# Batch loops renumbered from one, with the per-batch semaphores credited with one batch at the start

A Trainium2 kernel in raw Bass, reviewed for correctness before it was run.

## The reference

~~~python
import numpy as np
import jax
import jax.numpy as jnp
def _softmax(x, axis=-1):
    return jax.nn.softmax(x, axis=axis)
def _gelu(x):
    return jax.nn.gelu(x, approximate=True)
def _silu(x):
    return jax.nn.silu(x)
def _sigmoid(x):
    return jax.nn.sigmoid(x)
def _layernorm(x, axis=-1, eps=1e-05):
    m = jnp.mean(x, axis=axis, keepdims=True)
    v = jnp.var(x, axis=axis, keepdims=True)
    return (x - m) / jnp.sqrt(v + eps)
def _scatter_add(tgt, idx, src, axis=0):
    return tgt.at[idx].add(src)
def _segment_sum(src, seg, n):
    return jax.ops.segment_sum(src, seg, n)
kernel_name = 'mk_prb_d1_jaxref_r8_83dc16'
def setup_inputs(seed: int=0):
    np.random.seed(seed)
    _w = jnp.asarray
    def _L0_attn_setup():
        import jax, jax.numpy as jnp
        import numpy as np
        EPS = 1e-06
        def elu1(x):
            return jax.nn.elu(x) + 1.0
        def causal_linear_attention(q, k, v, chunk=128):
            b, h, s, d = q.shape
            sq, sk = (elu1(q), elu1(k))
            nc = s // chunk
            rs = lambda x: x.reshape(b, h, nc, chunk, d).transpose(2, 0, 1, 3, 4)
            sqc, skc, vc = (rs(sq), rs(sk), rs(v))
            mask = jnp.tril(jnp.ones((chunk, chunk), dtype=q.dtype))
            def step(carry, xs):
                S, z = carry
                qc, kc, vcc = xs
                scores = jnp.einsum('bhid,bhjd->bhij', qc, kc) * mask
                num = jnp.einsum('bhij,bhje->bhie', scores, vcc) + jnp.einsum('bhid,bhde->bhie', qc, S)
                den = scores.sum(-1) + jnp.einsum('bhid,bhd->bhi', qc, z)
                out = num / jnp.clip(den, EPS)[..., None]
                S = S + jnp.einsum('bhjd,bhje->bhde', kc, vcc)
                z = z + kc.sum(2)
                return ((S, z), out)
            S0 = jnp.zeros((b, h, d, d), q.dtype)
            z0 = jnp.zeros((b, h, d), q.dtype)
            _, outs = jax.lax.scan(step, (S0, z0), (sqc, skc, vc))
            return outs.transpose(1, 2, 0, 3, 4).reshape(b, h, s, d)
        B, S, H, NH, NM = (2, 512, 256, 16, 4)
        HD = H // NH
        key = jax.random.key(seed)
        ks = jax.random.split(key, 12)
        p = lambda k, shp: jax.random.normal(k, shp, dtype=jnp.float32) * 0.02
        return {'hidden_states': jax.random.normal(ks[0], (B, S, H), dtype=jnp.float32), 'w_q': p(ks[1], (H, H)), 'w_k': p(ks[2], (H, H)), 'w_v': p(ks[3], (H, H)), 'w_o': p(ks[4], (H, H)), 'eg_w1': p(ks[5], (H // 4, H)), 'eg_b1': jnp.zeros((H // 4,), jnp.float32), 'eg_w2': p(ks[6], (1, H // 4)), 'eg_b2': jnp.zeros((1,), jnp.float32), 'memory_gate': jnp.zeros((NH,), jnp.float32), 'fine_memories': jax.random.uniform(ks[7], (NM, NH, HD, HD), dtype=jnp.float32) * 0.1, 'fine_memory_norms': jax.random.uniform(ks[8], (NM, NH, HD), dtype=jnp.float32) + 0.1}
    _L0_attn_in = _L0_attn_setup()
    def _L0_ffn_setup():
        import jax, jax.numpy as jnp
        import numpy as np
        B, S, H = (2, 128, 256)
        E, K, F = (8, 2, 176)
        N_SHARED = 2
        FS = F * N_SHARED
        ROUTED_SCALE = 1.0
        def _swiglu_mlp(x, wg, wu, wd):
            return jax.nn.silu(x @ wg.T) * (x @ wu.T) @ wd.T
        key = jax.random.key(seed)
        ks = jax.random.split(key, 8)
        def w(k, shape, fan_in):
            return jax.random.normal(k, shape, jnp.float32) * (1.0 / np.sqrt(fan_in))
        return {'hidden_states': jax.random.normal(ks[0], (B, S, H), jnp.float32), 'gate_weight': w(ks[1], (E, H), H), 'w_gate': w(ks[2], (E, F, H), H), 'w_up': w(ks[3], (E, F, H), H), 'w_down': w(ks[4], (E, H, F), F), 'sw_gate': w(ks[5], (FS, H), H), 'sw_up': w(ks[6], (FS, H), H), 'sw_down': w(ks[7], (H, FS), FS)}
    _L0_ffn_in = _L0_ffn_setup()
    _d = {'L0_attn_hidden_states': _L0_attn_in['hidden_states'], 'L0_attn_w_q': _L0_attn_in['w_q'], 'L0_attn_w_k': _L0_attn_in['w_k'], 'L0_attn_w_v': _L0_attn_in['w_v'], 'L0_attn_w_o': _L0_attn_in['w_o'], 'L0_attn_eg_w1': _L0_attn_in['eg_w1'], 'L0_attn_eg_b1': _L0_attn_in['eg_b1'], 'L0_attn_eg_w2': _L0_attn_in['eg_w2'], 'L0_attn_eg_b2': _L0_attn_in['eg_b2'], 'L0_attn_memory_gate': _L0_attn_in['memory_gate'], 'L0_attn_fine_memories': _L0_attn_in['fine_memories'], 'L0_attn_fine_memory_norms': _L0_attn_in['fine_memory_norms'], 'L0_ffn_gate_weight': _L0_ffn_in['gate_weight'], 'L0_ffn_w_gate': _L0_ffn_in['w_gate'], 'L0_ffn_w_up': _L0_ffn_in['w_up'], 'L0_ffn_w_down': _L0_ffn_in['w_down'], 'L0_ffn_sw_gate': _L0_ffn_in['sw_gate'], 'L0_ffn_sw_up': _L0_ffn_in['sw_up'], 'L0_ffn_sw_down': _L0_ffn_in['sw_down']}
    _x0 = _d['L0_attn_hidden_states']
    _d['L0_attn_hidden_states'] = jax.random.normal(jax.random.fold_in(jax.random.key(seed), 1), (4, 1024, 256), dtype=_x0.dtype)
    del _x0
    return _d
def reference(L0_attn_hidden_states, L0_attn_w_q, L0_attn_w_k, L0_attn_w_v, L0_attn_w_o, L0_attn_eg_w1, L0_attn_eg_b1, L0_attn_eg_w2, L0_attn_eg_b2, L0_attn_memory_gate, L0_attn_fine_memories, L0_attn_fine_memory_norms, L0_ffn_gate_weight, L0_ffn_w_gate, L0_ffn_w_up, L0_ffn_w_down, L0_ffn_sw_gate, L0_ffn_sw_up, L0_ffn_sw_down):
    def _L0_attn_ref(hidden_states, w_q, w_k, w_v, w_o, eg_w1, eg_b1, eg_w2, eg_b2, memory_gate, fine_memories, fine_memory_norms):
        import jax, jax.numpy as jnp
        import numpy as np
        EPS = 1e-06
        def elu1(x):
            return jax.nn.elu(x) + 1.0
        def causal_linear_attention(q, k, v, chunk=128):
            b, h, s, d = q.shape
            sq, sk = (elu1(q), elu1(k))
            nc = s // chunk
            rs = lambda x: x.reshape(b, h, nc, chunk, d).transpose(2, 0, 1, 3, 4)
            sqc, skc, vc = (rs(sq), rs(sk), rs(v))
            mask = jnp.tril(jnp.ones((chunk, chunk), dtype=q.dtype))
            def step(carry, xs):
                S, z = carry
                qc, kc, vcc = xs
                scores = jnp.einsum('bhid,bhjd->bhij', qc, kc) * mask
                num = jnp.einsum('bhij,bhje->bhie', scores, vcc) + jnp.einsum('bhid,bhde->bhie', qc, S)
                den = scores.sum(-1) + jnp.einsum('bhid,bhd->bhi', qc, z)
                out = num / jnp.clip(den, EPS)[..., None]
                S = S + jnp.einsum('bhjd,bhje->bhde', kc, vcc)
                z = z + kc.sum(2)
                return ((S, z), out)
            S0 = jnp.zeros((b, h, d, d), q.dtype)
            z0 = jnp.zeros((b, h, d), q.dtype)
            _, outs = jax.lax.scan(step, (S0, z0), (sqc, skc, vc))
            return outs.transpose(1, 2, 0, 3, 4).reshape(b, h, s, d)
        B, S, H = hidden_states.shape
        NH = memory_gate.shape[0]
        HD = H // NH
        split = lambda x: x.reshape(B, S, NH, HD).transpose(0, 2, 1, 3)
        q = split(hidden_states @ w_q.T)
        k = split(hidden_states @ w_k.T)
        v = split(hidden_states @ w_v.T)
        sq = elu1(q)
        M = fine_memories.sum(0)
        z = fine_memory_norms.sum(0)
        a_c = jnp.einsum('bhsd,hde->bhse', sq, M)
        n_c = jnp.clip(jnp.einsum('bhsd,hd->bhs', sq, z), EPS)[..., None]
        out_coarse = jnp.where(z.sum() < EPS, 0.0, a_c / n_c)
        a_f = jnp.einsum('bhsd,mhde->mbhse', sq, fine_memories)
        n_f = jnp.einsum('bhsd,mhd->mbhs', sq, fine_memory_norms)
        bank_dead = (fine_memory_norms.sum((1, 2)) < EPS)[:, None, None, None, None]
        outs = jnp.where(bank_dead, 0.0, a_f / jnp.clip(n_f, EPS)[..., None])
        rel = n_f.mean(-1)
        w = jax.nn.softmax(rel, axis=0)[..., None, None]
        out_fine = (outs * w).sum(0)
        coarse_repr = out_coarse.transpose(0, 2, 1, 3).reshape(B, S, H)
        gprob = jax.nn.sigmoid(jax.nn.relu(coarse_repr @ eg_w1.T + eg_b1) @ eg_w2.T + eg_b2)
        exp_prob = gprob.transpose(0, 2, 1)[..., None]
        memory_output = exp_prob * out_fine + (1.0 - exp_prob) * out_coarse
        local_output = causal_linear_attention(q, k, v)
        gate = jax.nn.sigmoid(memory_gate).reshape(1, NH, 1, 1)
        output = gate * memory_output + (1.0 - gate) * local_output
        output = output.transpose(0, 2, 1, 3).reshape(B, S, H)
        return output @ w_o.T
    def _L0_ffn_ref(hidden_states, gate_weight, w_gate, w_up, w_down, sw_gate, sw_up, sw_down):
        import jax, jax.numpy as jnp
        import numpy as np
        B, S, H = (2, 128, 256)
        E, K, F = (8, 2, 176)
        N_SHARED = 2
        FS = F * N_SHARED
        ROUTED_SCALE = 1.0
        def _swiglu_mlp(x, wg, wu, wd):
            return jax.nn.silu(x @ wg.T) * (x @ wu.T) @ wd.T
        b, s, h = hidden_states.shape
        x = hidden_states.reshape(-1, h)
        T = x.shape[0]
        logits = x.astype(jnp.float32) @ gate_weight.astype(jnp.float32).T
        scores = jax.nn.softmax(logits, axis=-1)
        topk_w, topk_idx = jax.lax.top_k(scores, K)
        topk_w = topk_w / (jnp.sum(topk_w, axis=-1, keepdims=True) + 1e-20)
        topk_w = topk_w * ROUTED_SCALE
        cw = jnp.zeros((T, E), jnp.float32).at[jnp.arange(T)[:, None], topk_idx].add(topk_w)
        g = jax.nn.silu(jnp.einsum('th,efh->tef', x, w_gate)) * jnp.einsum('th,efh->tef', x, w_up)
        expert_out = jnp.einsum('tef,ehf->teh', g, w_down)
        y = jnp.einsum('te,teh->th', cw, expert_out).reshape(b, s, h)
        y = y + _swiglu_mlp(x, sw_gate, sw_up, sw_down).reshape(b, s, h)
        return y
    x = L0_attn_hidden_states
    xn = _layernorm(x, axis=-1)
    x = x + _L0_attn_ref(xn, L0_attn_w_q, L0_attn_w_k, L0_attn_w_v, L0_attn_w_o, L0_attn_eg_w1, L0_attn_eg_b1, L0_attn_eg_w2, L0_attn_eg_b2, L0_attn_memory_gate, L0_attn_fine_memories, L0_attn_fine_memory_norms) + _L0_ffn_ref(xn, L0_ffn_gate_weight, L0_ffn_w_gate, L0_ffn_w_up, L0_ffn_w_down, L0_ffn_sw_gate, L0_ffn_sw_up, L0_ffn_sw_down)
    return x
_drawn_inputs = setup_inputs
def setup_inputs(seed=0):
    import zlib
    import numpy as np
    out = dict(_drawn_inputs(seed))
    spreads = {'L0_attn_eg_b1': (0.0, 2.0), 'L0_attn_memory_gate': (0.0, 0.8)}
    factors = {'L0_attn_w_q': 8.0,
     'L0_attn_w_k': 8.0,
     'L0_attn_w_v': 8.0,
     'L0_attn_w_o': 4.846,
     'L0_attn_eg_w1': 200.0,
     'L0_attn_eg_w2': 200.0,
     'L0_attn_fine_memories': 200.0,
     'L0_attn_fine_memory_norms': 200.0}
    for name, (base, spread) in spreads.items():
        noise = np.random.default_rng([zlib.crc32(name.encode()), seed]).standard_normal(out[name].shape)
        drawn = base * np.exp(spread * noise) if base else spread * noise
        out[name] = jnp.asarray(drawn.astype(out[name].dtype))
    for name, factor in factors.items():
        out[name] = (out[name] * factor).astype(out[name].dtype)
    return out
~~~

## The kernel before

This version passed the check below.

Parts that the change does not touch are left out, as marked.

~~~python
import numpy as np
import concourse.bass as bass
from concourse import mybir
from contextlib import ExitStack
F32 = mybir.dt.float32
F32R = mybir.dt.float32r
BF16 = mybir.dt.bfloat16
ALU = mybir.AluOpType
ACT = mybir.ActivationFunctionType
AX = mybir.AxisListType
P = 128
B, SEQ, H = 4, 1024, 256
NT = SEQ // P
NS = 2
ST = SEQ // NS
TS = ST // P
KC = H // P
NH, HD, NM = 16, 16, 4
HH = NH // KC
HE = HD + 1
E, F, FS = 8, 176, 352
FR = E * F + FS
NF = -(-FR // P)
G1 = H // 4
EPS = 1e-6
LN_EPS = 1e-5
CW3 = 3 * E + 1
FROWS = [min(P, FR - f * P) for f in range(NF)]
FFN_STEPS = [(s, f, part) for s in range(NS) for f in range(NF) for part in ("gate", "up", "down")]
FFN = []
# ... lines 31 to 71 left out
ORDER = tile_order()
NR = 3
RING = [("xT", s, kc) for s in range(NS) for kc in range(KC)]
# ... lines 75 to 80 left out
TURN = {use: n for n, use in enumerate(RING)}
USES = [len(range(r, len(RING), NR)) for r in range(NR)]
DVE_LINKS = 100
POOL_LINKS = 17
def build(nc, d, out_t):
    ctx = ExitStack()
    with ctx:
        def sb(name, shape, dt=F32):
            return ctx.enter_context(nc.sbuf_tensor(name, shape, dt))
        def sem(name):
            return ctx.enter_context(nc.semaphore(name))
# ... lines 92 to 167 left out
        ring = [ctx.enter_context(nc.psum_tensor(f"ring{i}", [P, 512], F32)) for i in range(NR)]
        ps_g = ctx.enter_context(nc.psum_tensor("ps_g", [P, ST], F32))
        ps_u = ctx.enter_context(nc.psum_tensor("ps_u", [P, ST], F32))
        ps_c = ctx.enter_context(nc.psum_tensor("ps_c", [P, ST], F32))
        ps_y = [ctx.enter_context(nc.psum_tensor(f"ps_y{i}", [P, ST], F32)) for i in range(KC)]
# ... lines 173 to 205 left out
                loads.append((d[name][kc * P:(kc + 1) * P, :], w, kc, FR, None))
        for lo, hi in ((0, 7), (7, NF - 1)):
            loads.append((d["wd_t"][lo * P:hi * P, :].rearrange("(f p) n -> p f n", p=P),
                          wd, (lo, hi), (hi - lo) * H, H))
        loads.append((d["wd_t"][(NF - 1) * P:FR, :], wd, "last", H, None))
        def staged(n):
            _, w, where, size, inner = loads[n]
            st = stage[n % 2][:, 0:size]
            if where == "last":
                rows = FROWS[-1]
                return st[0:rows, :], w[0][0:rows, NF - 1, :], w[1][0:rows, NF - 1, :]
            if where is None:
                return (st.rearrange("p (k n) -> p k n", n=inner), w[0][:, :, :], w[1][:, :, :])
            if isinstance(where, tuple):
                a, z = where
                return (st.rearrange("p (k n) -> p k n", n=inner), w[0][:, a:z, :], w[1][:, a:z, :])
            return st, w[0][:, where, :], w[1][:, where, :]
        mem_c = prod[:, :, 0, 0:NM * HD]
        nrm_c = part[:, :, 0, 0:NM]
        nsum = part[:, 0, 1, 0:NM + 1]
        csum = part[:, 1, 1, 0:HD]
        csum2 = part[:, 1, 1, HD:2 * HD]
        nc_sum = part[:, 0, 1, 16:16 + KC]
        sel_f = x_in[0:CW3, :, :].rearrange("p t n -> p (t n)")[:, 0:NF * P]
        last_reader = {
            "xT": (s_xl, NS * KC), "q": (s_elu, 2 * NS * KC), "k": (s_elu, 2 * NS * KC), "v": (s_v, NT),
            "mean": (s_mean, 1), "cwT": (s_cwT, NS), "norms": (s_coarse, NT), "keys": (s_ktok, NT),
            "scores": (s_probs, 4 * NT), "outT": (s_attT, NT), "coarseT": (s_coarseT, NT),
            "hidden": (s_hid, NT), "local": (s_local, NT), "gate": (s_e, NT), "state": (s_kvm, NT - 1),
            "fine": (s_prod, KC * NT)}
        def reads_until(name, n, j):
            if name in ("xT", "q"):
                return n * KC + j + 1
            if name == "k":
                return NS * KC + n * KC + j + 1
            return {"scores": 4 * n + j, "fine": KC * n + j}.get(name, n) + 1
        def bank(*use):
            return ring[TURN[use] % NR]
        def use_bank(pe, b, *use):
            n = TURN[use]
            if n >= NR:
                before = RING[n - NR]
                signal, times = last_reader[before[0]]
                pe.wait_ge(signal, b * times + reads_until(*before))
            else:
                before = [u for i, u in enumerate(RING) if i % NR == n][-1]
                signal, times = last_reader[before[0]]
                pe.wait_ge(signal, b * times)
            return ring[n % NR]
        block = ctx.enter_context(nc.Block())
        @block.sync
        def _(sp):
            for name, t in (("ident", ident), ("causal", causal), ("parity", parity),
                            ("same_head", same_head), ("rank_e", rank_e)):
                sp.dma_start(t[:, :], d[name]).then_inc(s_const, 16)
            sp.dma_start(wo[:, :, :], d["wo_t"].rearrange("(k p) n -> p k n", p=P)).then_inc(s_small, 16)
            sp.dma_start(w1[:, :, :], d["eg_w1_t"].rearrange("(k p) n -> p k n", p=P)).then_inc(s_small, 16)
            sp.dma_start(b1[:, :], d["eg_b1"]).then_inc(s_small, 16)
            sp.dma_start(w2[:, :], d["eg_w2_t"]).then_inc(s_small, 16)
            sp.dma_start(b2[:, :], d["eg_b2"]).then_inc(s_small, 16)
            sp.dma_start(gate[:, :], d["memory_gate"]).then_inc(s_small, 16)
            sp.dma_start(mem_c, d["mem"].rearrange("(k p) n -> p k n", p=P)).then_inc(s_small, 16)
            sp.dma_start(nrm_c, d["norms"].rearrange("(k p) n -> p k n", p=P)).then_inc(s_small, 16)
            sp.dma_start(sel_f, d["select"]).then_inc(s_psel, 16)
            for n in range(len(loads)):
                if n >= 2:
                    sp.wait_ge(s_wl, n - 1)
                st, _, _ = staged(n)
                sp.dma_start(st, loads[n][0]).then_inc(s_stage[n % 2], 16)
            sp.wait_ge(s_selected, 1)
            with sp.Fori(0, B) as b:
                sp.wait_ge(ready["xT"], b * NS * KC)
                sp.dma_start(x_in[:, :, :], x_tok[bass.ds(b, 1), :, :, :].rearrange("b p t c -> p (b t) c")
                             ).then_inc(s_x, 16)
                for s in range(NS):
                    sp.wait_ge(s_out, b * 16 * NS + 16 * s)
                    sp.dma_start(res[:, :, :], x_t[:, :, bass.ds(b * SEQ + s * ST, ST)]).then_inc(s_res, 16)
                    sp.wait_ge(s_sum, b * NS + s + 1)
                    sp.dma_start(out_v[:, :, bass.ds(b * SEQ + s * ST, ST)], res[:, :, :]).then_inc(s_out, 16)
            sp.wait_ge(s_out, B * NS * 16)
        @block.tensor
        def _(pe):
            pe.wait_ge(s_ones, 1)
            pe.wait_ge(s_small, 8 * 16)
            for m in range(KC):
                mm = pe.matmul(ps_c[:, 0:NM], ones[:, :], nrm_c[:, m, :], start=(m == 0), stop=(m == KC - 1))
            mm.then_inc(s_nsum, 1)
            pe.wait_ge(s_pro, 1)
            pe.wait_ge(s_selected, 1)
            pe.wait_ge(s_const, 5 * 16)
            pe.wait_ge(s_wh, len(loads))
            pe.wait_ge(s_wl, len(loads))
            def three(out, a, b_, start, stop):
                pe.matmul(out, a[0], b_[0], start=start, stop=False)
                pe.matmul(out, a[0], b_[1], start=False, stop=False)
                return pe.matmul(out, a[1], b_[0], start=False, stop=stop)
            with pe.Fori(0, B) as b:
                for s in range(NS):
                    pe.wait_ge(s_xn, b * NT + (s + 1) * TS)
                    for kc in range(KC):
                        ps = use_bank(pe, b, "xT", s, kc)
                        for j in range(TS):
                            mm = pe.transpose(ps[:, j * P:(j + 1) * P],
                                              x_in[:, s * TS + j, kc * P:(kc + 1) * P], ident[:, :])
                        mm.then_inc(ready["xT"], 1)
                def project(name, w, s, m):
                    ps = use_bank(pe, b, name, s, m)
                    for kc in range(KC):
                        mm = three(ps[:, :], [w[i][:, kc, m * P:(m + 1) * P] for i in range(2)],
                                   [xT[i][:, kc, s * ST:(s + 1) * ST] for i in range(2)],
                                   kc == 0, kc == KC - 1)
                    mm.then_inc(ready[name], 1)
                for s in range(NS):
                    pe.wait_ge(s_xl, b * NS * KC + (s + 1) * KC)
                    for m in range(KC):
                        project("q", wq, s, m)
                for t in range(NT):
                    ps = use_bank(pe, b, "v", t, 0)
                    for kc in range(KC):
                        mm = three(ps[:, 0:H + E], [xT[i][:, kc, t * P:(t + 1) * P] for i in range(2)],
                                   [wv[i][:, kc, :] for i in range(2)], kc == 0, kc == KC - 1)
                    mm.then_inc(ready["v"], 1)
                ps = use_bank(pe, b, "mean", 0, 0)
                pe.wait_ge(s_qmean, b + 1)
                for m in range(KC):
                    mm = pe.matmul(ps[:, m * NM * HH:(m + 1) * NM * HH], qmean[:, m, :],
                                   coarse_bd[:, m, P:P + NM * HH], start=True, stop=True)
                mm.then_inc(ready["mean"], 1)
                for s in range(NS):
                    for m in range(KC):
                        project("k", wk, s, m)
                pe.wait_ge(s_cw3, b + 1)
                for s in range(NS):
                    ps = use_bank(pe, b, "cwT", s, 0)
                    for j in range(TS):
                        mm = pe.transpose(ps[0:CW3, j * P:(j + 1) * P], cw3[:, s * TS + j, :], ident[:, :])
                    mm.then_inc(ready["cwT"], 1)
                pe.wait_ge(s_cwT, b * NS + NS)
                pe.wait_ge(s_sk, b * NS * KC + NS * KC)
                for what, n, j in ORDER:
                    t = n
                    tok = slice(t * P, (t + 1) * P)
                    if what == "ffn":
# ... lines 349 to 352 left out
                        if part_ == "gate":
                            pe.wait_ge(s_hf, b * NS * NF + k)
                            pe.matmul(ps_c[0:rows, :], sel[:, f * P:f * P + rows], cwT[:, sup],
                                      start=True, stop=True).then_inc(s_c, 1)
                            pe.wait_ge(s_silu, b * NS * NF + k)
                            for kc in range(KC):
                                mm = three(ps_g[0:rows, :], [wg[i][:, kc, f * P:f * P + rows] for i in range(2)],
                                           [xT[i][:, kc, sup] for i in range(2)], kc == 0, kc == KC - 1)
                            mm.then_inc(s_g, 1)
                        elif part_ == "up":
                            pe.wait_ge(s_gu, b * NS * NF + k)
                            for kc in range(KC):
                                mm = three(ps_u[0:rows, :], [wu[i][:, kc, f * P:f * P + rows] for i in range(2)],
# ... lines 366 to 397 left out
                    elif what == "scores":
                        pe.wait_ge(s_qm, b * NT + t + 1)
                        rows = slice(32 * j, 32 * j + 32)
                        for m in range(KC):
                            mm = pe.matmul(ps[:, 2 * m * P:2 * (m + 1) * P], skT[rows, m, tok],
                                           qm[rows, m, :, :], start=True, stop=True)
                    elif what == "outT":
                        pe.wait_ge(s_att, b * NT + t + 1)
                        for m in range(KC):
                            mm = pe.transpose(ps[:, m * P:(m + 1) * P], att[:, m * P:(m + 1) * P], ident[:, :])
                    elif what == "coarseT":
                        pe.wait_ge(s_coarse, b * NT + t + 1)
                        for m in range(KC):
                            mm = pe.transpose(ps[:, m * P:(m + 1) * P], coarse[:, m * P:(m + 1) * P], ident[:, :])
                    elif what == "hidden":
                        pe.wait_ge(s_coarseT, b * NT + t + 1)
                        for m in range(KC):
                            mm = pe.matmul(ps[0:G1, 0:P], w1[:, m, :], coarseT[:, m, :],
                                           start=(m == 0), stop=(m == KC - 1))
                    elif what == "local":
                        pe.wait_ge(s_state, b * NT + t + 1)
                        for m in range(KC):
                            pe.matmul(ps[:, m * HH * HE:(m + 1) * HH * HE], sqT[:, m, tok], state[:, m, :],
                                      start=(m == 0), stop=False)
                        for g in range(4):
                            pe.wait_ge(s_probs, b * NT * 4 + t * 4 + g + 1)
                            for i in range(4):
                                h = (i // 2) * HH + 2 * g + i % 2
                                mm = pe.matmul(ps[:, h * HE:(h + 1) * HE], probs[:, g, i, :],
                                               v1[:, t, h, :], start=False, stop=(g == 3 and i == 3))
                    elif what == "gate":
                        pe.wait_ge(s_hid, b * NT + t + 1)
                        mm = pe.matmul(ps[:, 0:1], hid[:, :], w2[:, :], start=True, stop=True)
                    elif what == "state":
                        pe.wait_ge(s_ktok, b * NT + t + 1)
                        for m in range(KC):
                            mm = pe.matmul(ps[:, m * HH * HE:(m + 1) * HH * HE], k_tok[:, m * P:(m + 1) * P],
                                           v1[:, t, m * HH:(m + 1) * HH, :], start=True, stop=True)
                    elif what == "fine":
                        mm = pe.matmul(ps[:, :], sqT[:, j, tok],
                                       fine_bd[:, j, :, :, :], start=True, stop=True)
                    mm.then_inc(ready[what], 1)
        @block.scalar
        def _(act):
            act.wait_ge(s_small, 8 * 16)
            act.activation(keep[:, :], gate[:, :], ACT.Exp, scale=-1.0).then_inc(s_gexp, 1)
            for n in range(len(loads)):
                act.wait_ge(s_stage[n % 2], 16 * (n // 2 + 1))
                st, hi, _ = staged(n)
                act.activation(hi, st, ACT.Copy).then_inc(s_wh, 1)
            act.wait_ge(s_wl, len(loads))
            with act.Fori(0, B) as b:
                def elu(name, s, m):
                    ps = bank(name, s, m)
                    k = s * KC + m
                    act.wait_ge(ready[name], b * NS * KC + k + 1)
                    n = k + (name == "k") * NS * KC
                    if n < 2:
                        act.wait_ge(s_sk, b * NS * KC)
                    elif n < NS * KC + 2:
                        act.wait_ge(s_sq, b * NS * KC + n - 1)
                    else:
                        act.wait_ge(s_sk, b * NS * KC + n - NS * KC - 1)
                    act.activation(elu_e[:, n % 2, :], ps[:, :], ACT.Exp)
                    act.activation(elu_r[:, n % 2, :], ps[:, :], ACT.Relu).then_inc(s_elu, 1)
                for s in range(NS):
                    for kc in range(KC):
                        n = s * KC + kc
                        act.wait_ge(ready["xT"], b * NS * KC + n + 1)
                        act.activation(xT[0][:, kc, s * ST:(s + 1) * ST], bank("xT", s, kc)[:, :],
                                       ACT.Copy).then_inc(s_xh, 1)
                for s in range(NS):
                    for m in range(KC):
                        elu("q", s, m)
                for t in range(NT):
                    act.wait_ge(ready["v"], b * NT + t + 1)
                    ps = bank("v", t, 0)
                    act.activation(v1[:, t, :, 0:HD], ps[:, 0:H].rearrange("p (h e) -> p h e", e=HD), ACT.Copy)
                    act.activation(logit[:, t, :], ps[:, H:H + E], ACT.Copy).then_inc(s_v, 1)
                act.wait_ge(s_mx, b + 1)
                act.activation(mw[:, :, :, :], mw[:, :, :, :], ACT.Exp).then_inc(s_mexp, 1)
                act.wait_ge(s_rx, b + 1)
                act.activation(r_exp[:, :, :], r_a[:, :, :], ACT.Exp).then_inc(s_rexp, 1)
                for s in range(NS):
                    for m in range(KC):
                        elu("k", s, m)
                for s in range(NS):
                    act.wait_ge(ready["cwT"], b * NS + s + 1)
                    act.activation(cwT[:, s * ST:(s + 1) * ST], bank("cwT", s, 0)[0:CW3, :],
                                   ACT.Copy).then_inc(s_cwT, 1)
                for what, n, j in ORDER:
                    t = n
                    if what == "ffn":
                        s, f, part_ = FFN[n]
                        k = s * NF + f
                        if part_ == "gate":
                            rows = FROWS[f]
                            act.wait_ge(s_g, b * NS * NF + k + 1)
                            act.wait_ge(s_gu, b * NS * NF + k)
                            act.activation(silu[0:rows, :], ps_g[0:rows, :], ACT.Silu).then_inc(s_silu, 1)
                        elif part_ == "down" and f < NF:
                            rows = FROWS[f]
                            act.wait_ge(s_hf, b * NS * NF + k + 1)
                            act.wait_ge(s_down, b * NS * NF + k)
                            act.activation(hT[0][0:rows, :], hf[0:rows, :], ACT.Copy).then_inc(s_hh, 1)
                    elif what == "keys":
                        act.wait_ge(ready["keys"], b * NT + t + 1)
                        act.wait_ge(ready["state"], b * (NT - 1) + t)
                        act.activation(k_tok[:, :], bank("keys", t, 0)[:, 0:H], ACT.Copy).then_inc(s_ktok, 1)
                    elif what == "outT":
                        act.wait_ge(ready["outT"], b * NT + t + 1)
                        if t % TS == 0:
                            act.wait_ge(s_y, b * NS + t // TS)
                        act.activation(attT[:, :, (t % TS) * P:(t % TS + 1) * P],
                                       bank("outT", t, 0)[:, 0:H].rearrange("p (k n) -> p k n", k=KC),
                                       ACT.Copy).then_inc(s_attT, 1)
                    elif what == "coarseT":
                        act.wait_ge(ready["coarseT"], b * NT + t + 1)
                        act.wait_ge(ready["hidden"], b * NT + t)
                        act.activation(coarseT[:, :, :],
                                       bank("coarseT", t, 0)[:, 0:H].rearrange("p (k n) -> p k n", k=KC),
                                       ACT.Copy).then_inc(s_coarseT, 1)
                    elif what == "hidden":
                        act.wait_ge(ready["hidden"], b * NT + t + 1)
                        act.wait_ge(ready["gate"], b * NT + t)
                        act.activation(hid[:, :], bank("hidden", t, 0)[0:G1, 0:P], ACT.Relu,
                                       bias=b1[:, 0:1]).then_inc(s_hid, 1)
                    elif what == "gate":
                        act.wait_ge(ready["gate"], b * NT + t + 1)
                        act.wait_ge(s_rest, b * NT + t)
                        act.activation(e_t[:, 0:1], bank("gate", t, 0)[:, 0:1], ACT.Tanh,
                                       bias=b2[:, 0:1], scale=0.5).then_inc(s_e, 1)
        @block.vector
        def _(dve):
# ... lines 532 to 553 left out
                        same_head[:, :].unsqueeze(2).broadcast_to([P, HH, HD]), ALU.mult)
                    link(dve.tensor_tensor(
                        coarse_bd[:, m, P + i * HH:P + (i + 1) * HH], same_head[:, :],
                        nrm_c[:, m, i:i + 1].broadcast_to([P, HH]), ALU.mult))
                link(dve.tensor_tensor(csum, mem_c[:, m, 0:HD], mem_c[:, m, HD:2 * HD], ALU.add))
                link(dve.tensor_tensor(csum2, csum, mem_c[:, m, 2 * HD:3 * HD], ALU.add))
                link(dve.tensor_tensor(csum, csum2, mem_c[:, m, 3 * HD:4 * HD], ALU.add))
                link(dve.tensor_tensor(
                    coarse_bd[:, m, 0:P].rearrange("p (h e) -> p h e", e=HD),
                    csum.unsqueeze(1).broadcast_to([P, HH, HD]),
                    same_head[:, :].unsqueeze(2).broadcast_to([P, HH, HD]), ALU.mult))
                link(dve.tensor_reduce(nc_sum[:, m:m + 1], nrm_c[:, m, :], AX.X, ALU.add))
                link(dve.tensor_scalar(coarse_bd[:, m, P + NM * HH:P + (NM + 1) * HH], same_head[:, :],
                                       nc_sum[:, m:m + 1], None, ALU.mult))
            dve.wait_ge(s_nsum, 1)
            link(dve.tensor_copy(nsum[:, 0:NM], ps_c[:, 0:NM]))
            link(dve.tensor_reduce(nsum[:, NM:NM + 1], nsum[:, 0:NM], AX.X, ALU.add))
            dve.tensor_scalar(alive[:, :], nsum, EPS, None, ALU.is_ge).then_inc(s_pro, 1)
            dve.wait_ge(s_psel, 16)
            dve.tensor_copy(sel[:, :], sel_f).then_inc(s_selected, 1)
            for n in range(len(loads)):
                dve.wait_ge(s_wh, n + 1)
                st, hi, lo = staged(n)
                dve.tensor_tensor(lo, st, hi.bitcast(F32), ALU.subtract).then_inc(s_wl, 1)
            with dve.Fori(0, B) as b:
                links[:] = [0, s_dve, b * DVE_LINKS]
                dve.wait_ge(s_x, b * 16 + 16)
                for t in range(NT):
                    ins = dve.bn_stats(stats[:, t, :], x_in[:, t, :])
                link(ins)
                dve.memset(state[:, :, :], 0.0).then_inc(s_state, 1)
                for t in range(NT):
                    ins = dve.bn_aggr(meanvar[:, t, :], stats[:, t, :])
                ins.then_inc(s_mv, 1)
                dve.wait_ge(s_rstd, b + 1)
                for t in range(NT):
                    dve.tensor_scalar(x_in[:, t, :], x_in[:, t, :], meanvar[:, t, 0:1], rstd[:, t:t + 1],
                                      ALU.subtract, ALU.mult).then_inc(s_xn, 1)
                for s in range(NS):
                    for kc in range(KC):
                        sup = slice(s * ST, (s + 1) * ST)
                        dve.wait_ge(s_xh, b * NS * KC + s * KC + kc + 1)
                        dve.tensor_tensor(xT[1][:, kc, sup], bank("xT", s, kc)[:, :],
                                          xT[0][:, kc, sup].bitcast(F32), ALU.subtract).then_inc(s_xl, 1)
                for s in range(NS):
                    for m in range(KC):
                        k = s * KC + m
                        dve.wait_ge(s_elu, b * 2 * NS * KC + k + 1)
                        dve.scalar_tensor_tensor(sqT[:, m, s * ST:(s + 1) * ST], elu_e[:, k % 2, :], 1.0,
                                                 elu_r[:, k % 2, :], ALU.min, ALU.add,
                                                 accum_out=qsum[:, m, s:s + 1]).then_inc(s_sq, 1)
                dve.wait_ge(s_sq, b * NS * KC + NS * KC)
                link(dve.tensor_tensor(qtot[:, :], qsum[:, :, 0], qsum[:, :, 1], ALU.add))
                for m in range(KC):
                    ins = dve.tensor_scalar(qmean[:, m, :], ones[:, :], qtot[:, m:m + 1], 1.0 / SEQ,
                                            ALU.mult, ALU.mult)
                ins.then_inc(s_qmean, 1)
                mw_by_memory = mw[:, :, :, :].rearrange("p k n h -> p k h n")
                dve.wait_ge(ready["mean"], b + 1)
                dve.tensor_copy(mw[:, :, :, :].rearrange("p k n h -> p (k n h)"),
                                bank("mean", 0, 0)[:, 0:KC * NM * HH]).then_inc(s_mean, 1)
                dve.wait_ge(s_mean, b + 1)
                link(dve.tensor_reduce(mw_m[:, 0, :, :], mw_by_memory, AX.X, ALU.max))
                dve.tensor_tensor(mw[:, :, :, :], mw[:, :, :, :],
                                  mw_m[:, 0, :, :].unsqueeze(2).broadcast_to([P, KC, NM, HH]),
                                  ALU.subtract).then_inc(s_mx, 1)
                def over_experts(x):
                    return x.unsqueeze(2).broadcast_to([P, NT, E])
                by_rank = rank_e[:, :].unsqueeze(1).broadcast_to([P, NT, E])
                dve.wait_ge(s_v, b * NT + NT)
                link(dve.tensor_reduce(r_m[:, 0, :], logit[:, :, :], AX.X, ALU.max))
                dve.tensor_tensor(r_a[:, :, :], logit[:, :, :], over_experts(r_m[:, 0, :]),
                                  ALU.subtract).then_inc(s_rx, 1)
                link(dve.tensor_tensor(r_b[:, :, :], logit[:, :, :], over_experts(r_m[:, 0, :]), ALU.is_equal))
                link(dve.tensor_tensor(r_b[:, :, :], r_b[:, :, :], by_rank, ALU.mult))
# ... lines 629 to 637 left out
                link(dve.tensor_tensor(r_sel[:, :, :], r_sel[:, :, :], r_c[:, :, :], ALU.add))
                dve.wait_ge(s_rexp, b + 1)
                link(dve.tensor_tensor(r_a[:, :, :], r_sel[:, :, :], r_exp[:, :, :], ALU.mult))
                dve.tensor_reduce(r_m[:, 4, :], r_exp[:, :, :], AX.X, ALU.add)
# ... lines 642 to 669 left out
                for what, n, j in ORDER:
# ... lines 671 to 695 left out
                    if what == "norms":
# ... lines 697 to 706 left out
                        link(dve.tensor_scalar(rn[:, :, NM, :], rn[:, :, NM, :], alive[:, NM:NM + 1],
                                               None, ALU.mult))
                        dve.wait_ge(ready["coarseT"], b * NT + t)
                        dve.tensor_tensor(coarse[:, :].rearrange("p (k h e) -> p k h e", k=KC, e=HD),
                                          both[:, :, 0:P].rearrange("p k (h e) -> p k h e", e=HD),
                                          rn[:, :, NM, :].unsqueeze(3).broadcast_to([P, KC, HH, HD]),
                                          ALU.mult).then_inc(s_coarse, 1)
                    elif what == "scores":
                        dve.wait_ge(ready["scores"], b * 4 * NT + 4 * t + j + 1)
                        dve.wait_ge(ready["local"], b * NT + t)
                        dve.tensor_tensor(probs[:, j, :, :], ps[:, :].rearrange("p (h i) -> p h i", i=P),
                                          causal[:, :].unsqueeze(1).broadcast_to([P, 4, P]),
                                          ALU.mult).then_inc(s_probs, 1)
                    elif what == "local":
                        heads = ps[:, 0:NH * HE].rearrange("p (h e) -> p h e", e=HE)
                        dve.wait_ge(ready["local"], b * NT + t + 1)
                        link(dve.tensor_scalar(den[:, :], heads[:, :, HD], EPS, None, ALU.max))
                        link(dve.reciprocal(den[:, :], den[:, :]))
                        link(dve.tensor_tensor(den[:, :], den[:, :], keep[:, :], ALU.mult))
                        dve.tensor_tensor(local[:, :].rearrange("p (h e) -> p h e", e=HD), heads[:, :, 0:HD],
                                          den[:, :].unsqueeze(2).broadcast_to([P, NH, HD]),
                                          ALU.mult).then_inc(s_local, 1)
                    elif what == "gate":
                        dve.wait_ge(s_e, b * NT + t + 1)
                        dve.tensor_scalar(e_t[:, 1:2], e_t[:, 0:1], 0.5, 0.5, ALU.mult, ALU.add)
                        link(dve.tensor_scalar(e_t[:, 2:3], e_t[:, 0:1], -0.5, 0.5, ALU.mult, ALU.add))
# ... lines 733 to 736 left out
                        link(dve.tensor_scalar(coef_c[:, :], gate[:, :], e_t[:, 2:3], None, ALU.mult))
                        dve.wait_ge(s_att, b * NT + t)
                        link(dve.tensor_tensor(rest[:, :].rearrange("p (h e) -> p h e", e=HD),
                                               coarse[:, :].rearrange("p (h e) -> p h e", e=HD),
                                               coef_c[:, :].unsqueeze(2).broadcast_to([P, NH, HD]), ALU.mult))
                        dve.tensor_tensor(rest[:, :], rest[:, :], local[:, :], ALU.add).then_inc(s_rest, 1)
                    elif what == "state":
                        dve.wait_ge(ready["state"], b * (NT - 1) + t + 1)
                        dve.tensor_tensor(kvm[:, :, :].rearrange("p k (h e) -> p k h e", e=HE),
                                          ps[:, 0:KC * HH * HE].rearrange("p (k h e) -> p k h e", k=KC, e=HE),
                                          same_head[:, :].unsqueeze(1).unsqueeze(3)
                                          .broadcast_to([P, KC, HH, HE]), ALU.mult).then_inc(s_kvm, 1)
                        dve.wait_ge(s_kvm, b * (NT - 1) + t + 1)
                        dve.tensor_tensor(state[:, :, :], state[:, :, :], kvm[:, :, :],
                                          ALU.add).then_inc(s_state, 1)
                    elif what == "fine":
                        dve.wait_ge(ready["fine"], b * KC * NT + KC * t + j + 1)
                        if j == 0:
                            dve.wait_ge(s_att, b * NT + t)
                        dve.tensor_tensor(prod[:, j, :, :].rearrange("p n (h e) -> p (n h) e", e=HD),
                                          ps[:, :].rearrange("p (m e) -> p m e", e=HD),
                                          coef[:, j, :, :].rearrange("p n h -> p (n h)").unsqueeze(2)
                                          .broadcast_to([P, NM * HH, HD]), ALU.mult).then_inc(s_prod, 1)
                assert links[0] == DVE_LINKS, links[0]
        @block.gpsimd
        def _(pool):
            pool.wait_ge(s_half, 1)
            with pool.Fori(0, B) as b:
                links = [0]
                def link(ins):
                    links[0] += 1
                    ins.then_inc(s_pool, 1)
                    pool.wait_ge(s_pool, b * POOL_LINKS + links[0])
                pool.wait_ge(s_mv, b + 1)
                link(pool.tensor_tensor(varp[:, :], meanvar[:, :, 1], ln_eps[:, :], ALU.add))
                pool.tensor_tensor(rstd[:, :], varp[:, :], half_neg[:, :], ALU.pow).then_inc(s_rstd, 1)
                for what, n, j in ORDER:
                    t = n
                    if what == "ffn":
                        s, f, part_ = FFN[n]
                        k = s * NF + f
                        if part_ == "down" and f < NF:
                            rows = FROWS[f]
                            pool.wait_ge(s_hh, b * NS * NF + k + 1)
                            pool.tensor_tensor(hT[1][0:rows, :], hf[0:rows, :],
                                               hT[0][0:rows, :].bitcast(F32),
                                               ALU.subtract).then_inc(s_hl, 1)
                    elif what == "fine" and j == KC - 1:
                        pool.wait_ge(s_prod, b * KC * NT + KC * (t + 1))
                        link(pool.tensor_tensor(part[:, :, :, :], prod[:, :, 0:2, :], prod[:, :, 2:4, :], ALU.add))
                        pool.wait_ge(ready["outT"], b * NT + t)
                        link(pool.tensor_tensor(att[:, :].rearrange("p (k n) -> p k n", k=KC),
                                                part[:, :, 0, :], part[:, :, 1, :], ALU.add))
                        pool.tensor_tensor(att[:, :], att[:, :], rest[:, :], ALU.add).then_inc(s_att, 1)
                assert links[0] == POOL_LINKS, links[0]
def kernel(**inputs):
# ... lines 793 to 824 left out
    d = {k: nc.dram_tensor("in_" + k, v.shape, mybir.dt.from_np(v.dtype), kind="ExternalInput").ap()
         for k, v in arrays.items()}
    out_t = nc.dram_tensor("out_t", (H, B * SEQ), F32, kind="ExternalOutput").ap()
# ... lines 828 to 836 left out
~~~

## The change

Every engine's batch loop now runs over 1..B instead of 0..B-1, as though a finished batch 0 had come first. The GpSimd stream first adds one batch's worth of increments to each semaphore the loops count, taken from the table `per_batch`. The wait formulas in `b` therefore stay as written, and the first trip waits on real credits instead of on zero. Only the DRAM offsets, which use `b - 1`, and the final output wait change.

~~~diff
--- before.py
+++ after.py
@@ -226,8 +226,23 @@
         csum = part[:, 1, 1, 0:HD]
         csum2 = part[:, 1, 1, HD:2 * HD]
         nc_sum = part[:, 0, 1, 16:16 + KC]
         sel_f = x_in[0:CW3, :, :].rearrange("p t n -> p (t n)")[:, 0:NF * P]
+        blocks = NS * NF
+        per_batch = [
+            (s_x, 16), (s_res, 16 * NS), (s_out, 16 * NS), (s_sum, NS), (s_y, NS),
+            (s_mv, 1), (s_rstd, 1), (s_xn, NT), (s_xh, NS * KC), (s_xl, NS * KC),
+            (s_elu, 2 * NS * KC), (s_sq, NS * KC), (s_sk, NS * KC), (s_qmean, 1), (s_mean, 1), (s_mx, 1),
+            (s_mexp, 1), (s_v, NT), (s_rx, 1), (s_rexp, 1), (s_cw3, 1), (s_cwT, NS), (s_qm, NT),
+            (s_ktok, NT), (s_probs, 4 * NT), (s_kvm, NT - 1), (s_state, NT), (s_local, NT), (s_coarse, NT),
+            (s_coarseT, NT), (s_hid, NT), (s_e, NT), (s_prod, KC * NT), (s_rest, NT), (s_att, NT),
+            (s_attT, NT), (s_g, blocks), (s_u, blocks), (s_c, blocks), (s_silu, blocks), (s_gu, blocks),
+            (s_hf, blocks), (s_hh, blocks), (s_hl, blocks), (s_down, blocks),
+            (s_dve, DVE_LINKS), (s_pool, POOL_LINKS)]
+        per_batch += [(ready[name], n) for name, n in (
+            ("xT", NS * KC), ("q", NS * KC), ("v", NT), ("mean", 1), ("k", NS * KC), ("cwT", NS),
+            ("norms", NT), ("keys", NT), ("scores", 4 * NT), ("outT", NT), ("coarseT", NT),
+            ("hidden", NT), ("local", NT), ("gate", NT), ("state", NT - 1), ("fine", KC * NT))]
         last_reader = {
             "xT": (s_xl, NS * KC), "q": (s_elu, 2 * NS * KC), "k": (s_elu, 2 * NS * KC), "v": (s_v, NT),
             "mean": (s_mean, 1), "cwT": (s_cwT, NS), "norms": (s_coarse, NT), "keys": (s_ktok, NT),
             "scores": (s_probs, 4 * NT), "outT": (s_attT, NT), "coarseT": (s_coarseT, NT),
@@ -272,18 +287,18 @@
                     sp.wait_ge(s_wl, n - 1)
                 st, _, _ = staged(n)
                 sp.dma_start(st, loads[n][0]).then_inc(s_stage[n % 2], 16)
             sp.wait_ge(s_selected, 1)
-            with sp.Fori(0, B) as b:
+            with sp.Fori(1, B + 1) as b:
                 sp.wait_ge(ready["xT"], b * NS * KC)
-                sp.dma_start(x_in[:, :, :], x_tok[bass.ds(b, 1), :, :, :].rearrange("b p t c -> p (b t) c")
+                sp.dma_start(x_in[:, :, :], x_tok[bass.ds(b - 1, 1), :, :, :].rearrange("b p t c -> p (b t) c")
                              ).then_inc(s_x, 16)
                 for s in range(NS):
                     sp.wait_ge(s_out, b * 16 * NS + 16 * s)
-                    sp.dma_start(res[:, :, :], x_t[:, :, bass.ds(b * SEQ + s * ST, ST)]).then_inc(s_res, 16)
+                    sp.dma_start(res[:, :, :], x_t[:, :, bass.ds((b - 1) * SEQ + s * ST, ST)]).then_inc(s_res, 16)
                     sp.wait_ge(s_sum, b * NS + s + 1)
-                    sp.dma_start(out_v[:, :, bass.ds(b * SEQ + s * ST, ST)], res[:, :, :]).then_inc(s_out, 16)
-            sp.wait_ge(s_out, B * NS * 16)
+                    sp.dma_start(out_v[:, :, bass.ds((b - 1) * SEQ + s * ST, ST)], res[:, :, :]).then_inc(s_out, 16)
+            sp.wait_ge(s_out, (B + 1) * NS * 16)
         @block.tensor
         def _(pe):
             pe.wait_ge(s_ones, 1)
             pe.wait_ge(s_small, 8 * 16)
@@ -298,9 +313,9 @@
             def three(out, a, b_, start, stop):
                 pe.matmul(out, a[0], b_[0], start=start, stop=False)
                 pe.matmul(out, a[0], b_[1], start=False, stop=False)
                 return pe.matmul(out, a[1], b_[0], start=False, stop=stop)
-            with pe.Fori(0, B) as b:
+            with pe.Fori(1, B + 1) as b:
                 for s in range(NS):
                     pe.wait_ge(s_xn, b * NT + (s + 1) * TS)
                     for kc in range(KC):
                         ps = use_bank(pe, b, "xT", s, kc)
@@ -445,9 +460,9 @@
                 act.wait_ge(s_stage[n % 2], 16 * (n // 2 + 1))
                 st, hi, _ = staged(n)
                 act.activation(hi, st, ACT.Copy).then_inc(s_wh, 1)
             act.wait_ge(s_wl, len(loads))
-            with act.Fori(0, B) as b:
+            with act.Fori(1, B + 1) as b:
                 def elu(name, s, m):
                     ps = bank(name, s, m)
                     k = s * KC + m
                     act.wait_ge(ready[name], b * NS * KC + k + 1)
@@ -574,9 +589,9 @@
             for n in range(len(loads)):
                 dve.wait_ge(s_wh, n + 1)
                 st, hi, lo = staged(n)
                 dve.tensor_tensor(lo, st, hi.bitcast(F32), ALU.subtract).then_inc(s_wl, 1)
-            with dve.Fori(0, B) as b:
+            with dve.Fori(1, B + 1) as b:
                 links[:] = [0, s_dve, b * DVE_LINKS]
                 dve.wait_ge(s_x, b * 16 + 16)
                 for t in range(NT):
                     ins = dve.bn_stats(stats[:, t, :], x_in[:, t, :])
@@ -759,10 +774,12 @@
                                           .broadcast_to([P, NM * HH, HD]), ALU.mult).then_inc(s_prod, 1)
                 assert links[0] == DVE_LINKS, links[0]
         @block.gpsimd
         def _(pool):
+            for signal, count in per_batch:
+                pool.sem_inc(signal, count)
             pool.wait_ge(s_half, 1)
-            with pool.Fori(0, B) as b:
+            with pool.Fori(1, B + 1) as b:
                 links = [0]
                 def link(ins):
                     links[0] += 1
                     ins.then_inc(s_pool, 1)
~~~

## The check

The check is the build for the chip, then a run in the instruction-level simulator with its race detector on. The run must end, and the outputs must be finite and agree with the reference within bounds. The ways it can end:

A. it passes
B. a data race: two accesses to the same memory (SBUF, PSUM or DRAM) that nothing orders, a PSUM bank conflict among them
C. a semaphore race: a wait that different increments can meet, or an increment or clear that is not ordered with a wait and can change what the wait sees
D. deadlock or hang: instructions wait on each other for ever, whether the build finds the cycle, the simulator stops, or the run times out
E. NaN or inf turns up in an output or on the way
F. wrong values: finite, but they differ from the reference by more than the check allows
G. a read of memory that was never written or still holds another tile's data, or an access out of bounds
H. the build refuses the kernel: no space, an operand or instruction that the hardware rules do not allow, or a check of the builder such as low-precision accumulation
I. the chip stops the program with an error

## The review, before the run

The change leaves tiles, banks and arithmetic alone. It can break in three main ways: the credit table is wrong, the credits are not ordered with the engines' own increments, or the added instruction is not allowed.

**Credit counts.** For each semaphore, the credit must equal the multiplier of `b` in its waits.
- `s_x` is credited 16. DVE waits `b * 16 + 16` = 32, which is the credit plus one DMA.
- `s_out` is credited 32. SP waits 32, 48, then 64 in trip 2. The final wait `(B + 1) * NS * 16` is 160, and 32 + 8·16 = 160.
- `s_sum` is 2 against `b * NS + s + 1`.
- `s_elu` is 8, `s_sq` and `s_sk` are 4, and `s_xn` is 8. These agree with their waits.
- `s_state` is 8: one memset plus seven updates, against `b * NT + t + 1`. `s_kvm` and `ready["state"]` are 7, against `b * (NT - 1)`.
- `s_probs` and `ready["scores"]` are 32. `s_prod` and `ready["fine"]` are 16.
- The FFN semaphores get `NS * NF` = 28, since 1760 rows make 14 blocks. The visible waits use `b * NS * NF + k`.
- `s_dve` is 100 and `s_pool` is 17, the asserted link counts. Pool has 1 + 2·8 = 17 links.
- Each `(signal, times)` pair in `last_reader` has the same figure in `per_batch`, so `use_bank`'s `b * times` opens the first ring turns.
- All 16 `ready` names are present.

**Missing names.** Every `b`-scaled semaphore in the visible code is in the table. The visible setup semaphores (`s_wl`, `s_wh`, `s_stage`, `s_small`, `s_selected`, `s_half` and the like) are rightly left out. A loop semaphore confined to the omitted lines would deadlock trip 1, but nothing suggests one exists.

**Two producers per semaphore.** This is the main suspicion, because Pool now adds to counters owned by PE, ACT, DVE or DMA.
- SP's first loop instruction, `sp.wait_ge(ready["xT"], b * NS * KC)`, needs 4. Only Pool can supply it, because PE's increments depend on the load SP issues next.
- `ready["xT"]` follows the entire first list. Credits for `s_x`, `s_res`, `s_out`, `s_dve`, `s_state` and `s_mv` therefore precede SP's DMAs. DVE's increments follow through `s_x` >= 32.
- The other 15 `ready` credits may still be pending at that point. PE cannot touch them before `s_xn` >= 12, which DVE supplies only after `dve.wait_ge(s_rstd, b + 1)`. Pool raises `s_rstd` to 2 after all its `sem_inc`s in program order.
- ACT's first loop wait is `ready["xT"]` >= 5, which comes later still.

So each credit happens before every other increment of its semaphore. No first-trip wait can be met without the credit either. For example, `ready["q"]` >= 5 is out of reach of PE's four increments alone.

**Deadlock.** The credits precede `pool.wait_ge(s_half, 1)` and wait for nothing. No cycle is added.

**Setup use of credited semaphores.** No visible setup instruction increments or waits on one. The DVE helper switches to `s_dve` inside the loop with its count reset. The old base `b * DVE_LINKS` started at 0, so setup must use another semaphore.

**Addresses.** `b - 1` runs 0..3, so `bass.ds(b - 1, 1)` and `(b - 1) * SEQ + s * ST` give the old offsets. Subtraction from a loop expression was already accepted in `b * NS * KC + n - 1`. The visible SBUF and PSUM slices do not use `b`.

**Data reuse.** Relative to the credited base, every wait asks for the same progress as before. `x_in` overlaying `sel_f` is still guarded by `s_selected`, and `res` by `s_out`. Values, dtypes and initialisation are unchanged.

**Least trust.** `pool.sem_inc(signal, count)` on `s_x`, `s_res` and `s_out` deserves it. The Trainium skill's page "DMA: Bandwidth & Descriptors" advises a dedicated semaphore that is zero at first DMA use, and these start at 16 or 32. The arithmetic holds, because the credits are multiples of 16 and land before the DMAs. A strict builder or a conservative detector could still object to mixed producers.

Chances: A 0.72, B 0.02, C 0.12, D 0.05, E 0.01, F 0.01, G 0.01, H 0.05, I 0.01.

Forecast: A

## The result

The version passed the check.

## Which parts matter

Each of these was run through the same check:

- the change without its part at lines 276 to 278 (from `with sp.Fori(0, B) as b:`) of the kernel before: was refused by the build ("IndexError: For AP AP { tensor: Py(0x7fe8aa0193a0), offset: Int(0), ap: BoxedI64Pairs([[4096, 128], [524288, 2], [1, 4096]]), const_val: None, runtime_checks: RuntimeChecks(None), dep_tracking_offset: None }, index DynSlice for dimension 2 may be out of range: dim.start bounded by [Some(-1024), 2048] may be negative. This range may be overly conservative - you can refine it with nc.s_assert_within/ge/le() /   line 845, in kernel: build(nc, d, out_t) /   line 271, in build: @block.sync")
- the change without its part at lines 282 to 285 (from `sp.dma_start(res[:, :, :], x_t[:, :, bass.ds(b * SEQ + s * ST, ST)]).t`) of the kernel before: was refused by the build ("IndexError: For AP AP { tensor: Py(0x7f04efc2d3a0), offset: Int(0), ap: BoxedI64Pairs([[4096, 128], [524288, 2], [1, 4096]]), const_val: None, runtime_checks: RuntimeChecks(None), dep_tracking_offset: None }, index DynSlice(start=RuntimeValue(val=BinaryOp(left=RuntimeValue(val=RegisterHandles(handles=(RegisterHandle(name="SP_SP___fori_85_i_snap_88", engine=SP),)), min_val=1, max_val=4, guaranteed_mod_val=0, out_of_modulus=1), right=RuntimeValue(val=1024, min_val=1024, max_val=1024, guaranteed_mod_val=0, out_of_modulus=1024), op=mult), min_val=1024, max_v")
- the change without its part at lines 578 to 764 (from `with dve.Fori(0, B) as b:`) of the kernel before: deadlocked ("DeadlockException: Deadlock detected! / simulate(): machine quiescent with 15 timeline(s) still parked — deadlock: /   core 0 I-153: parked on SemWait { wait: SyncWait { sync_type: semaphore, id: 121, ant_name: Some("s_xn"), wait_mode: sem_ge_reg, wait_value: None, wait_reg: Some("PE_tmp_149") }, receive_overhead_ns: 12 }")

## Why

The change holds because three numbers agree for every looped semaphore: the credit in `per_batch`, the increments one trip makes, and the factor of `b` in the waits. The credits also land before any other engine's increments on the same semaphore.

**Addresses and bounds.** SP's `b` now runs 1 to 4, and the offsets use `b - 1`. Two runs show that both halves are needed.
- With SP's loop left at `Fori(0, B)` and its `x_in` load at `b`, but the `res` and output offsets at `b - 1`, the build refused a start "bounded by [Some(-1024), 2048]". That is (0 - 1)·1024 to (3 - 1)·1024.
- With the old `res` and output offsets kept under the new loop, the build refused the index. The message shows `max_val=4`, and 4·1024 starts past the last column of a 4096-wide tensor.

The second run also put back the old final wait. That value, 128, is reached after the credit of 32 and six of the eight stores. The build stopped first, so the effect of that wait alone is not run.

**The credit opens the first trip.** In code order:
- SP's `sp.wait_ge(ready["xT"], b * NS * KC)` stands before its load of `x_in`.
- DVE's `dve.wait_ge(s_x, b * 16 + 16)` stands before its increments of `s_xn`.
- PE's `pe.wait_ge(s_xn, b * NT + (s + 1) * TS)` stands before the transposes that raise `ready["xT"]`.

At `b` = 1, SP needs 4 on `ready["xT"]`, and only the credit can supply it. The third run left out lines 578 to 764, which hold the DVE loop bounds, the `sem_inc` loop and the Pool loop bounds. It deadlocked.

The printed waiter is PE on `s_xn`, which needs 12. From the code, SP then waits for PE, PE for DVE, and DVE for SP's load. The tool text shows only PE's wait. The run removes three things together, so it does not price each one.

**Order of credits and real increments.** `ready["xT"]` is the first entry of the second list, so its credit follows every credit of the first list in Pool's program. SP's loads therefore follow the credits of `s_x`, `s_res` and `s_out`, and DVE's increments follow `s_x` at 32.

PE's loop work starts after `s_xn` reaches 12. That needs four normalisations, which wait for `s_rstd` at 2. Pool makes that real increment after the whole credit loop. ACT's first loop wait is for `ready["xT"]` at 5, which PE must raise. By then every credit is in.

**The odd counts.** `s_kvm` and `ready["state"]` get `NT - 1` = 7, matching `b * (NT - 1)`. A credit of 8 on `ready["state"]` would meet DVE's first wait, for 8, before PE had filled the bank (not run). `s_state` gets 8, for the memset and seven updates. `s_dve` and `s_pool` get 100 and 17, the figures the two `assert` lines hold.

**What is not settled.** No run reorders the list, alters one count, or leaves only the credits out. Whether the race detector would object to a credit unordered with real increments is not run. Some producers stand in omitted lines; for those, the pass is the evidence.

## On a chip

The simulator accepted `s_x`, `s_res` and `s_out` standing at 16 or 32 when their first DMA runs. The Trainium skill's page "DMA: Bandwidth & Descriptors" asks for a dedicated semaphore that is 0 at first DMA use, so this change departs from that rule and nothing shown tests it on a chip. That Pool's `sem_inc` instructions land in program order on silicon rests on the code's order alone.

## The review in hindsight

The forecast was right. The deciding step was to order the credits instead of only counting them: "`ready["xT"]` follows the entire first list", and then the path through `s_rstd` that holds PE back until Pool has finished crediting. It also found that SP's first wait can be met only by Pool, which agrees with the deadlock in the run that left out the credits together with the DVE and Pool loop bounds.

The address check, "`b - 1` runs 0..3", agrees with the two build refusals. The worry about a strict builder or detector objecting to mixed producers was kept at a low chance, and the pass closes it for the simulator.

One sentence holds but is thinly supported: "No first-trip wait can be met without the credit either." Its example is `ready["q"]` at 5, which lies above what one trip makes. Waits equal to the credit behave differently by count alone. `act.wait_ge(s_sk, b * NS * KC)` asks for 4, and the trip itself makes four increments of `s_sk`. What closes these is the ordering argument given just before, not the reach of the counts.

## What to carry to other kernels

When a loop is renumbered, change its bounds and every address that uses the index together, and where semaphores are also credited, raise any final total by the credit. Here either half of the address change alone was refused by the build. When semaphores are credited in advance, match each credit to the factor of the loop index in its waits. Then place the first wait that only a credit can meet, and show that every credit precedes the other engines' increments. For semaphores that DMAs raise, compare the starting value with the skill page's rule of zero at first DMA use.
